# A change to a kernel

A Trainium2 kernel in raw Bass. Each change is traced through the code before it is run; then its result is given, and at the end why.

## The inputs

From the reference program:

~~~python
kernel_name = 'mk_macaron_d2_jaxref_r8_e0b0c8'
~~~

The reference program's inputs, by name, type and shape:

~~~text
L0_attn_x: float32 [4, 512, 128]
L0_attn_wq: float32 [128, 128]
L0_attn_wk: float32 [128, 128]
L0_attn_wv: float32 [128, 128]
L0_attn_out_w: float32 [128, 128]
L0_attn_out_b: float32 [128]
L0_ffn_q_node_w: float32 [15, 128]
L0_ffn_q_node_b: float32 [15]
L0_ffn_q_w1: float32 [16, 128, 64]
L0_ffn_q_b1: float32 [16, 64]
L0_ffn_q_w2: float32 [16, 64, 128]
L0_ffn_q_b2: float32 [16, 128]
L0_ffn_k_node_w: float32 [15, 128]
L0_ffn_k_node_b: float32 [15]
L0_ffn_k_w1: float32 [16, 128, 64]
L0_ffn_k_b1: float32 [16, 64]
L0_ffn_k_w2: float32 [16, 64, 128]
L0_ffn_k_b2: float32 [16, 128]
L0_ffn_v_node_w: float32 [15, 128]
L0_ffn_v_node_b: float32 [15]
L0_ffn_v_w1: float32 [16, 128, 64]
L0_ffn_v_b1: float32 [16, 64]
L0_ffn_v_w2: float32 [16, 64, 128]
L0_ffn_v_b2: float32 [16, 128]
L1_attn_norm_w: float32 [128]
L1_attn_W_in: float32 [128, 512]
L1_attn_conv_w: float32 [256, 4]
L1_attn_conv_b: float32 [256]
L1_attn_W_x: float32 [256, 96]
L1_attn_W_dt: float32 [64, 256]
L1_attn_b_dt: float32 [256]
L1_attn_A_log: float32 [256, 16]
L1_attn_D: float32 [256]
L1_attn_W_out: float32 [256, 128]
L1_ffn_gate_w: float32 [8, 128]
L1_ffn_gate_bias: float32 [8]
L1_ffn_w1: float32 [8, 256, 128]
L1_ffn_w2: float32 [8, 128, 256]
L1_ffn_w3: float32 [8, 256, 128]
L1_ffn_sw1: float32 [256, 128]
L1_ffn_sw2: float32 [128, 256]
L1_ffn_sw3: float32 [256, 128]
~~~

## The kernel

This version passes the check below. Parts that the changes do not touch are left out, as marked.

~~~python
from contextlib import ExitStack
import numpy as np
import concourse.bass as bass
from concourse import mybir
F32 = mybir.dt.float32
F32R = mybir.dt.float32r
BF16 = mybir.dt.bfloat16
ALU = mybir.AluOpType
ACT = mybir.ActivationFunctionType
AX_X = mybir.AxisListType.X
P = 128
T = 512
NT = T // P
BATCHES = 4
PAIRS = BATCHES // 2
LEAVES, LEAF_W, TREES = 16, 64, 3
M1 = LEAVES * LEAF_W // P
STEPS = TREES * M1
EXPERTS, MLPS = 8, 9
MSTEPS = MLPS * 2
HEADS, DH, SLOTS = 16, 8, 6
NSTATE, NHALF = 16, 2
EPS = 1e-5
LEAF_SCALE = float(np.float32(1.0) / np.sqrt(P).astype(np.float32))
HALF_ROOT = float(np.sqrt(np.float32(0.5)))
HEAD_SCALE = float(1.0 / np.sqrt(np.float32(DH)))
LAYERS = ["ffn", "mha", "ffn", "moe", "mamba", "moe"]
UNITS = [(kind, slot) for _ in range(PAIRS) for kind in LAYERS for slot in range(2)]
# ... lines 29 to 43 left out
    for step in range(NS2):
        at = [int(early + rate * (step + n)) for n in range(2)]
# ... lines 46 to 52 left out
HEADS_JOBS = [job for step in sorted(HEADS_PLAN) for job in HEADS_PLAN[step]]
DVE_STAGES = {0: "stats", 2: "rows", 4: "rms", 6: "low", 8: "first", 10: "second", 12: "third",
              14: "fourth", 15: "ranks", 16: "combine", 17: "row"}
POOL_STAGES = {0: "guess", 3: "rms", 8: "exp 0", 9: "exp 1", 10: "exp 2", 11: "exp 3"}
ACT_STAGES = {5: "high", 8: "exp 0"}
PE_STAGES = {4: "turn", 7: "first", 9: "second", 11: "third", 13: "fourth", 18: "weights"}
HEAD_DVE_STAGES = {0: "stats", 2: "rows", 6: "low", 7: "first", 9: "second", 10: "third", 11: "fourth", 12: "k first",
# ... lines 60 to 66 stand in the diff
SPLIT_AT.update({(1, i): 8 + n for n, i in enumerate((10, 12, 14))})
SMALL_AT = 8
MOE_LAG = 2
# ... lines 70 to 73 left out
HEAD_ROTATIONS = ["first", "second", "k first", "k second"]
HEAD_RESIDUALS = ["third", "fourth", "k rest", "k last"]
HEAD_LAG = 11
def stage_at(table, i, kind):
    late = ("turn", "high", "low")
    if kind == "mha" and table is not POOL_STAGES:
# ... lines 80 to 87 left out
class Signal:
    def __init__(self, sem, kind, per, step=1):
        self.sem, self.kind, self.per, self.step = sem, kind, per, step
        self.made = 0
    def by(self, instruction):
        self.made += 1
        instruction.then_inc(self.sem, self.step)
    def at(self, k, i):
        assert 0 <= k * self.per + i and i < self.per and k < COUNT[self.kind]
        return (k * self.per + i + 1) * self.step
    def whole(self):
        assert self.made == self.per * COUNT[self.kind], (self.made, self.per, self.kind)
def program(nc, A, out):
    with ExitStack() as ctx:
        def sb(name, shape, dt=F32, stack=ctx):
            return stack.enter_context(nc.sbuf_tensor(name, shape, dt))
        def sem(name):
            return ctx.enter_context(nc.semaphore(name))
        bank = ctx.enter_context(nc.psum_tensor("bank", [P, 8, T], F32))
        fw1 = [sb(f"fw1_{s}", [P, TREES, M1 * P], F32R) for s in "hl"]
        fw2 = [sb(f"fw2_{s}", [P, TREES, M1, P], F32R) for s in "hl"]
        mw = [sb(f"mw_{s}", [P, MLPS, 4, P], F32R) for s in "hl"]
        mw2 = sb("mw2", [P, MLPS, 2, P])
# ... lines 111 to 121 stand in the diff
        euler = sb("euler", [P, NT, EXPERTS])
        wx = sb("wx", [P, NHALF, 96])
        wdt = sb("wdt", [64, NHALF, P])
# ... lines 125 to 131 stand in the diff
        gate_b = sb("gate_b", [P, EXPERTS])
        tri = sb("tri", [P, EXPERTS, EXPERTS])
        ident = sb("ident", [P, P])
        cbf = sb("cbf", [P, 3, P], BF16)
        identb, mask_qk, mask_kq = cbf[:, 0, :], cbf[:, 1, :], cbf[:, 2, :]
        tree = sb("tree", [96, TREES, P], BF16)
        pick = sb("pick", [96, 32], BF16)
        X = sb("X", [P, BATCHES, NT, P])
        xn = sb("xn", [P, 2, NT, P])
        xT = [sb(f"xT_{s}", [P, 2, T], F32R) for s in "hl"]
        R = sb("R", [P, 2, TREES, T], BF16)
        xm = [R[:, p, 0:2, :].rearrange("p a t -> p (a t)").bitcast(F32).rearrange("p (t d) -> p t d", t=NT)
              for p in range(2)]
        cmp = [R[:, p, 1:3, :].rearrange("p a t -> p (a t)").bitcast(F32)
# ... lines 146 to 165 left out
        def split_dst(n, c):
            what = SPLITS[n]
            if what == "aw":
                return aw[c][:].rearrange("p n d -> p (n d)")
            if what == "win":
                return win[c][:].rearrange("p n d -> p (n d)")
            return mwf[c][:, what * MW1:(what + 1) * MW1]
        def split_src(n):
            return w_stage[:, n % 2, 0:5 * P if SPLITS[n] == "aw" else MW1]
        s = ExitStack()
        f_h = [sb(f"f_h{c}", [P, 4, T], F32R, s) for c in "hl"]
        f_q = [sb(f"f_q{c}", [P, T], F32R, s) for c in "hl"]
        f_k = [sb(f"f_k{c}", [P, T], F32R, s) for c in "hl"]
        f_vT = sb("f_vT", [P, T], F32, s)
        f_v = sb("f_v", [P, NT, P], F32, s)
        f_p = sb("f_p", [P, 2, T], F32, s)
# ... lines 182 to 189 stand in the diff
        m_t = sb("m_t", [P, 2, T], F32, s)
        m_h = sb("m_h", [P, 3, T], F32, s)
        m_yT = sb("m_yT", [P, T], F32, s)
        s.close()
        s = ExitStack()
        a_q = sb("a_q", [P, HEADS // 2, T], BF16, s)
# ... lines 196 to 207 stand in the diff
        a_mT = R[0:12, 1, 2]
        def a_rot(p):
            return [xn[:, b].rearrange("p t d -> p (t d)") for b in (p, 1 - p)]
# ... lines 211 to 224 left out
        n_mid = sb("n_mid", [96, T], BF16, s)
        s.close()
        n_cv = n_cor = n_hc
# ... lines 228 to 233 stand in the diff
            return signals[-1]
        early_in = sem("early_in")
        small_in = sem("small_in")
        bias_in = sem("bias_in")
        fw_in = [sem(f"fw_in_{n}") for n in range(2 * TREES)]
# ... lines 239 to 255 left out
        t_sc = sig("t_sc", "ffn", 1)
        t_bit = sig("t_bit", "ffn", 1)
        t_cnt = sig("t_cnt", "ffn", TREES)
        t_sel = sig("t_sel", "ffn", TREES)
        e_log = sig("e_log", "moe", 1)
        e_sub = sig("e_sub", "moe", 1)
        e_exp = sig("e_exp", "moe", NT)
# ... lines 263 to 269 stand in the diff
        f_evh = sig("f_evh", "ffn", TREES)
        f_evl = sig("f_evl", "ffn", 2)
        f_vtr = sig("f_vtr", "ffn", 1)
        f_vok = sig("f_vok", "ffn", 1)
        f_sco = sig("f_sco", "ffn", NT)
        f_max = sig("f_max", "ffn", NT)
        f_prob = sig("f_prob", "ffn", NT)
# ... lines 277 to 288 stand in the diff
        m_a = sig("m_a", "moe", MSTEPS)
        m_b = sig("m_b", "moe", MSTEPS)
# ... lines 291 to 298 left out
        a_proj = sig("a_proj", "mha", 4)
        a_took = sig("a_took", "mha", 4)
        a_vpr = sig("a_vpr", "mha", 1)
# ... lines 302 to 309 left out
        a_rld = sig("a_rld", "pair", 1, 16)
# ... lines 311 to 357 left out
        NU = len(UNITS)
# ... lines 359 to 382 left out
        def _(sp):
            def load(dst, src, signal):
                return sp.dma_start(dst, src).then_inc(signal, 16)
            def batch(b):
                load(X[:, b], A["x"][b].rearrange("t p d -> p t d"), x_in[b])
            def tree_weights(t, which):
                load(stage_fw[:, t, which, :], A[("fw1", "fw2")[which]][:, t * M1 * P:(t + 1) * M1 * P],
                     fw_in[2 * t + which])
            batch(0)
            for dst, name in ((col, "col"), (ident, "ident"), (tree, "tree")):
                load(dst[:], A[name], early_in)
# ... lines 394 to 400 stand in the diff
                for which in range(2):
                    tree_weights(t, which)
            small = [(t[:], name) for t, name in ((owT, "owT"), (wx, "wx"), (wdt, "wdt"), (wout, "wout"),
                                                  (amat, "a_log"), (gate_b, "gate_b"), (tri, "tri"),
                                                  (out_b, "out_b"), (cbf, "cbf"), (pick, "pick"), (mw2, "mw2"))]
            assert len(small) == NSMALL
            for dst, name in small:
                load(dst, A[name], small_in)
            for b in (2, 3):
                batch(b)
# ... lines 411 to 423 stand in the diff
                    else:
                        sp.wait_ge(a_s2.sem, a_s2.at(k - 1, NS2 - 1))
                    sp.wait_ge(a_wr.sem, a_wr.at(k, 11))
                    if k == 0:
                        sp.wait_ge(rows_in, 64)
                    for n in range(2):
                        pairs = slice(4 * n, 4 * n + 4)
                        a_ldq[n].by(sp.dma_start(a_q[:, pairs], stack_dram[0].rearrange("o r h t -> (o r) h t")[:, pairs]))
                        for odd in range(2):
                            a_ldk[n].by(sp.dma_start(a_k[64 * odd:64 * odd + 64, 8 * n + odd:8 * n + 8:2],
                                                     stack_dram[1, odd][:, pairs]))
                    for quad in range(QUADS):
                        sp.wait_ge(a_mok.sem, a_mok.at(k, quad))
                        a_mwr.by(sp.dma_start(max_dram[quad], a_mT))
                        sp.wait_ge(a_mwr.sem, a_mwr.at(k, quad))
                        for odd in range(2):
                            r = 64 * odd + MAX_ROW
                            a_mld[quad].by(sp.dma_start(a_q[r:r + 3, 2 * quad:2 * quad + 2],
# ... lines 442 to 449 stand in the diff
                            for odd in range(2):
                                src = a_parts[64 * odd:64 * odd + 64]
                                src = src[:, part:part + 1].to_broadcast([64, n, T]) if side == 0 else src[:, 0:n]
                                dst = stack_dram[side, odd, DH * slot:DH * (slot + n)]
                                a_wr.by(sp.dma_start(dst.rearrange("(c d) h t -> (d h) c t", c=n), src))
                if kind == "moe" and u % PER_PAIR >= PER_PAIR - 2:
                    if p == 1:
                        for n in range(2):
                            sp.wait_ge(m_res.sem, m_res.at(k - 1 + n, 0))
                            b = batch_of(u - 1 + n)
                            load(out[b].rearrange("t p d -> p t d"), X[:, b], x_out)
            sp.wait_ge(x_out, 16 * BATCHES)
        @block.gpsimd
        def _(pool):
            pool.memset(half[:], -0.5).then_inc(half_done, 1)
# ... lines 465 to 475 stand in the diff
            def prologue(u, stage):
                if u == NU:
                    return
                kind, p = UNITS[u]
                k = kth[u]
                if stage == "guess":
                    pool.wait_ge(g_var.sem, g_var.at(u, 0))
                    g_rsq.by(nc.gpsimd.tensor_tensor(y0, ve, half[:, :, 0], ALU.pow))
                if stage == "rms" and kind == "mamba":
                    pool.wait_ge(r_var.sem, r_var.at(k, 0))
                    r_rsq.by(nc.gpsimd.tensor_tensor(y0, ve, half[:, :, 0], ALU.pow))
                if stage in EXPS and kind == "moe" and UNITS[u - 1][0] == "moe":
                    t = EXPS.index(stage)
                    pool.wait_ge(e_sub.sem, e_sub.at(k, 0))
                    e_exp.by(nc.gpsimd.tensor_tensor(gexp[:, t], euler[:, t], glog[:, t], ALU.pow))
            def hand_over(u, i):
# ... lines 492 to 508 stand in the diff
                if kind == "mha":
                    if k % 2 == 0:
# ... lines 511 to 514 left out
                    prologue(u + 1, "guess")
                    if k % 2 == 0:
                        a_fill.by(nc.gpsimd.memset(a_v[:, :, :, DH:32], 1.0))
                if kind == "mamba":
# ... lines 519 to 522 left out
                    for n in range(2 * NSTATE):
# ... lines 524 to 528 left out
                        n_hcs.by(nc.gpsimd.tensor_tensor(n_hc[:, m, :], n_h[:, m, :], n_cs[:, n // 2 % 2, :],
                                                         ALU.mult))
                        if m == 1:
                            hand_over(u, n // 2)
                unit_end(pool, u)
# ... lines 534 to 540 stand in the diff
            def decay():
                act.activation(amat[:], amat[:], ACT.Exp).then_inc(amat_done, 1)
                act.wait_ge(amat_done, 1)
# ... lines 544 to 546 left out
            r_hi.by(act.activation(rw[0][:], stage_rw, ACT.Copy))
            tree_split(0, 0)
            act.wait_ge(bias_in, 32)
            bias_part(0, stage_b)
            act.wait_ge(b_lo.sem, b_lo.at(0, 0))
            bias_part(64, rest_b)
            def prologue(u, stage):
                if u == NU:
                    return
                kind, p = UNITS[u]
                k = kth[u]
                if stage == "high":
                    act.wait_ge(g_tr.sem, g_tr.at(u, 0))
                    g_xh.by(act.activation(xT[0][:, p, :], bank[:, 7, :], ACT.Copy,
                                           scale=norm_w if kind == "mamba" else 1.0))
                if stage == "exp 0" and kind == "moe" and UNITS[u - 1][0] != "moe":
                    act.wait_ge(e_sub.sem, e_sub.at(k, 0))
                    for t in range(NT):
                        e_exp.by(act.activation(gexp[:, t], glog[:, t], ACT.Exp))
                if stage in HEAD_PARTS and kind == "mha":
                    side, c = divmod(HEAD_PARTS.index(stage), 3)
                    if c == 0:
                        act.wait_ge(a_rotd.sem, a_rotd.at(k, side))
                    else:
                        act.wait_ge(a_res.sem, a_res.at(k, 2 * side + c - 1))
                    if side == 1 and c == 0:
                        act.wait_ge(a_wr.sem, a_wr.at(k, 5))
                    a_prt.by(act.activation(a_parts[:, c, :], a_rot(p)[0], ACT.Copy))
            def ffn(u, k):
# ... lines 576 to 585 stand in the diff
                        smalls(act)
                        decay()
                    if (k, i) in SPLIT_AT:
                        n = SPLIT_AT[k, i]
                        act.wait_ge(w_in[n % 2].sem, w_in[n % 2].at(0, n // 2))
                        w_hi.by(act.activation(split_dst(n, 0), split_src(n), ACT.Copy))
                    hand_over(u, i - FFN_LAG * p)
# ... lines 593 to 598 left out
                    if i in (11, 19):
                        t = (11, 19).index(i)
                        act.wait_ge(f_s2.sem, f_s2.at(k, M1 * t + M1 - 1))
# ... lines 602 to 606 left out
                act.wait_ge(f_s2.sem, f_s2.at(k, STEPS - 1))
# ... lines 608 to 615 left out
            def probs(k, qt):
# ... lines 617 to 619 left out
                f_prob.by(act.activation(f_p[:, qt % 2, :], bank[:, 5, :], ACT.Exp, bias=f_s[:, 1, qt:qt + 1],
                                         scale=LEAF_SCALE, accum_out=f_s[:, 2, qt:qt + 1]))
# ... lines 622 to 638 left out
            def mha(u, k):
# ... lines 640 to 709 left out
            def hand_over(u, i):
                if u + 1 < NU:
                    prologue(u + 1, stage_at(ACT_STAGES, i, UNITS[u + 1][0]))
            for stage in ACT_STAGES.values():
                prologue(0, stage)
            act.wait_ge(b_lo.sem, b_lo.at(0, 1))
            bias_part(96, rest_b)
            tree_split(0, 1)
            for u, (kind, p) in enumerate(UNITS):
                {"ffn": ffn, "moe": moe, "mha": mha, "mamba": mamba}[kind](u, kth[u])
                unit_end(act, u)
        @block.vector
        def _(dve):
# ... lines 723 to 729 stand in the diff
                                         fw_part(t, which, 0).bitcast(F32), ALU.subtract))
            def first_splits(stage):
                if stage == "stats":
                    dve.wait_ge(early_in, 16 * NEARLY)
                    dve.wait_ge(r_hi.sem, r_hi.at(0, 0))
                    V.tensor_tensor(rw[1][:], stage_rw, rw[0][:].bitcast(F32), ALU.subtract)
                if stage == "rows":
                    bias_rest(64, stage_b, 0)
                if stage == "rms":
                    tree_split(0, 0)
                if stage == "low":
                    bias_rest(96, rest_b, 1)
                if stage == "first":
                    tree_split(0, 1)
            steps = [0]
            def step(ins):
                steps[0] += 1
                ins.then_inc(dve_step, 1)
                dve.wait_ge(dve_step, steps[0])
# ... lines 749 to 753 left out
            def stats(src):
                for t in range(NT):
                    ins = V.bn_stats(st[:, t, :], src[:, t, :])
                step(ins)
                for t in range(NT):
                    ins = V.bn_aggr(mv[:, t, :], st[:, t, :])
                step(ins)
            def prologue(u, stage):
# ... lines 762 to 771 left out
                if stage == "rows":
# ... lines 773 to 775 left out
                    for t in range(NT):
                        ins = V.tensor_scalar(xn[:, p, t, :], X[:, batch_of(u), t, :], mv[:, t, 0:1], rstd[:, t:t + 1],
# ... lines 778 to 786 left out
                if stage == "rms" and kind == "mamba":
# ... lines 788 to 790 left out
                    for t in range(NT):
                        ins = V.tensor_scalar(xm[p][:, t, :], xn[:, p, t, :], rstd[:, t:t + 1], None, ALU.mult)
                    g_xn.by(ins)
                if stage == "low":
                    dve.wait_ge(g_xh.sem, g_xh.at(u, 0))
                    g_xl.by(V.scalar_tensor_tensor(xT[1][:, p, :], bank[:, 7, :], norm_w if kind == "mamba" else 1.0,
                                                   xT[0][:, p, :].bitcast(F32), ALU.mult, ALU.subtract))
                if kind == "ffn":
                    if stage == "first":
                        dve.wait_ge(t_sc.sem, t_sc.at(k, 0))
                        t_bit.by(V.tensor_scalar(dbit[:], bank[0:96, 7, :], node_b[0:96], 0.0, ALU.add, ALU.is_ge))
# ... lines 802 to 808 stand in the diff
                    if stage in HEAD_RESIDUALS:
                        residual(k, p, *divmod(HEAD_RESIDUALS.index(stage), 2))
                if kind == "moe":
                    if stage == "first":
# ... lines 813 to 815 left out
                        e_sub.by(V.tensor_tensor(glog, raw, per_token(gmax), ALU.subtract))
# ... lines 817 to 833 left out
            def ranks(cmp):
# ... lines 835 to 839 left out
                step(V.tensor_tensor(cmp[:, 1], cmp[:, 1], tri[:].unsqueeze(1).to_broadcast(full), ALU.mult))
                step(V.tensor_tensor(cmp[:, 0], cmp[:, 0], cmp[:, 1], ALU.add))
                step(V.tensor_reduce(grank, cmp[:, 0], AX_X, ALU.add))
            def combine():
                step(V.scalar_tensor_tensor(gcmb, grank, 1.5, gsc, ALU.is_lt, ALU.mult))
                step(V.tensor_copy(cparts[:, :, 0:8], gcmb))
                step(V.tensor_tensor(gr1, gcmb, cparts[:, :, 0:8], ALU.subtract))
                step(V.tensor_copy(cparts[:, :, 32:40], gr1))
                step(V.tensor_tensor(gr2, gr1, cparts[:, :, 32:40], ALU.subtract))
                e_prt.by(V.tensor_copy(cparts[:, :, 64:72], gr2))
            def add_rows(b, src, scale=1.0):
# ... lines 851 to 859 stand in the diff
                        smalls(dve)
                    if i >= 1 and (k, i - 1) in SPLIT_AT:
# ... lines 862 to 869 left out
                    hand_over(u, i - FFN_LAG * p)
                    if i in (11, 19):
                        t = (11, 19).index(i)
# ... lines 873 to 884 left out
            def low_part(n):
                dve.wait_ge(w_hi.sem, w_hi.at(0, n))
                w_lo.by(V.tensor_tensor(split_dst(n, 1), split_src(n), split_dst(n, 0).bitcast(F32), ALU.subtract))
# ... lines 888 to 890 left out
            def weighted(k, b):
                dve.wait_ge(f_prob.sem, f_prob.at(k, 3))
                step(V.reciprocal(f_s[:, 3, :], f_s[:, 2, :]))
                step(V.tensor_scalar(f_s[:, 4, :], f_s[:, 3, :], 0.5, None, ALU.mult))
                dve.wait_ge(f_pv.sem, f_pv.at(k, NT - 1))
# ... lines 896 to 902 stand in the diff
                f_max.by(V.tensor_scalar(f_s[:, 1, qt:qt + 1], f_s[:, 0, qt:qt + 1], -LEAF_SCALE, None, ALU.mult))
            def moe(u, k, p):
                for i in range(MSTEPS):
# ... lines 906 to 910 left out
                    if e < EXPERTS:
                        m_ts.by(V.tensor_tensor(m_t[:, i % 2, :], m_sl[:, i % 2, :], bank[:, 2 + i % 2, :], ALU.mult))
                        dve.wait_ge(m_ts.sem, m_ts.at(k, i))
                        dve.wait_ge(m_cr.sem, m_cr.at(k, e))
                        m_hs.by(V.tensor_tensor(m_h[:, i % 3, :], m_t[:, i % 2, :], bank[:, 4 + e % 2, :], ALU.mult))
# ... lines 916 to 926 left out
            def mha(u, k, p):
# ... lines 928 to 945 left out
            def normalise(k, g):
# ... lines 947 to 949 left out
                src = bank[:, job_bank(HEADS_JOBS.index(("rows", g))), :].rearrange("p (t c w) -> p t c w", t=NT, c=4)
# ... lines 951 to 954 left out
            def rotate(k, p, side, c):
                dve.wait_ge(a_rld.sem, a_rld.at(k // 2, 0))
# ... lines 957 to 968 left out
            def head_job(k, job, n):
                if job == "rows":
                    normalise(k, n)
                if job == "slot":
# ... lines 973 to 975 left out
                    src = bank[:, job_bank(HEADS_JOBS.index((job, n))), 0:nh * w].rearrange("p (h w) -> p h w", w=w)
# ... lines 977 to 986 left out
            def mamba(u, k, p):
# ... lines 988 to 993 left out
                for c in range(1, 4):
                    ins = V.scalar_tensor_tensor(n_cv[:, 0, :], n_xp[:, 0, c:c + T], conv_w[:, 0, c:c + 1],
# ... lines 996 to 1055 left out
        def _(pe):
            mm = nc.tensor.matmul
            pe.wait_ge(early_in, 16 * NEARLY)
            def product(dst, w, x, start=True, stop=True):
                mm(dst, w[0], x[0], start=start, stop=False)
                mm(dst, w[0], x[1], start=False, stop=False)
                return mm(dst, w[1], x[0], start=False, stop=stop)
            def xs(p):
                return [xT[0][:, p, :], xT[1][:, p, :]]
            def rows(dst, src, idn):
                for t in range(NT):
                    ins = nc.tensor.transpose(dst(t), src(t), idn)
# ... lines 1068 to 1070 left out
            def prologue(u, stage):
                if u == NU:
                    return
                kind, p = UNITS[u]
                k = kth[u]
                if stage == "turn":
                    pe.wait_ge(g_xn.sem, g_xn.at(u, 0))
                    src = xm[p] if kind == "mamba" else xn[:, p]
                    g_tr.by(rows(lambda t: bank[:, 7, t * P:(t + 1) * P], lambda t: src[:, t, :], ident[:]))
                if kind == "ffn":
                    if stage == "first":
                        pe.wait_ge(g_xl.sem, g_xl.at(u, 0))
                        t_sc.by(product(bank[0:96, 7, :], [rw[0][:, 0:96], rw[1][:, 0:96]], xs(p)))
                    if stage == "second":
                        pe.wait_ge(t_bit.sem, t_bit.at(k, 0))
                        t_cnt.by(mm(bank[:, 7, :], tree[:, 0, :], dbit[:], start=True, stop=True))
                    if stage in ("third", "fourth"):
                        t = ("third", "fourth").index(stage) + 1
                        pe.wait_ge(t_sel.sem, t_sel.at(k, t - 1))
                        t_cnt.by(mm(bank[:, 7, :], tree[:, t, :], dbit[:], start=True, stop=True))
                if kind == "mha" and stage in HEAD_ROTATIONS:
                    n = HEAD_ROTATIONS.index(stage)
                    if n == 0:
                        pe.wait_ge(w_lo.sem, w_lo.at(0, SPLITS.index("aw")))
                        pe.wait_ge(g_xl.sem, g_xl.at(u, 0))
                    else:
                        pe.wait_ge(a_took.sem, a_took.at(k, n - 1))
                    a_proj.by(product(bank[:, 7, :], [aw[c][:, n, :] for c in range(2)], xs(p)))
                if kind == "moe":
                    if stage == "first":
                        pe.wait_ge(g_xl.sem, g_xl.at(u, 0))
                        for t in range(NT):
                            x = [xT[c][:, p, t * P:(t + 1) * P] for c in range(2)]
                            ins = product(bank[:, 7, t * EXPERTS:(t + 1) * EXPERTS], x,
                                          [rw[0][:, 96:104], rw[1][:, 96:104]])
                        e_log.by(ins)
                    if stage == "weights":
                        pe.wait_ge(e_prt.sem, e_prt.at(k, 0))
                        tr = bank[0:96, 7, 0:T // 2].bitcast(BF16)
                        e_tr.by(rows(lambda t: tr[:, t * P:(t + 1) * P], lambda t: cparts[:, t, :], identb))
            def ready(u):
                kind, p = UNITS[u]
                pe.wait_ge(g_xl.sem, g_xl.at(u, 0))
            def ffn(u, k, p):
# ... lines 1115 to 1140 stand in the diff
                            pe.wait_ge(fw_lo.sem, fw_lo.at(0, 2 * t + 1))
                        if m == 0:
                            mm(acc, b2w[:, t, :], R[:, p, t, :], start=True, stop=False)
                        f_s2.by(product(acc, [fw2[c][:, t, m, :] for c in range(2)],
                                        [f_h[c][:, i2 % 4, :] for c in range(2)], start=False, stop=m == M1 - 1))
                    if p == 1 and i < FFN_LAG + 1:
                        attend(k - 1, ATTEND_AT.get(i, ()))
                    hand_over(u, i - FFN_LAG * p)
# ... lines 1149 to 1174 left out
            def weigh(k, qt):
                pe.wait_ge(f_pok.sem, f_pok.at(k, qt))
                pe.wait_ge(f_vok.sem, f_vok.at(k, 0))
                for kt in range(NT):
                    ins = mm(bank[:, 4, qt * P:(qt + 1) * P], f_pT[:, kt, qt * P:(qt + 1) * P], f_v[:, kt, :],
                             start=kt == 0, stop=kt == NT - 1)
                f_pv.by(ins)
            def moe(u, k, p):
                x = xs(p)
                ready(u)
                if k == 0:
                    pe.wait_ge(w_lo.sem, w_lo.at(0, len(SPLITS) - 1))
                for i in range(MSTEPS + 2):
# ... lines 1188 to 1202 left out
                    if i >= 2:
                        i2 = i - 2
                        e, m = divmod(i2, 2)
                        pe.wait_ge(m_hs.sem, m_hs.at(k, i2))
# ... lines 1207 to 1218 left out
            def mha(u, k, p):
                x = xs(p)
                ready(u)
                for t in range(NT):
                    ins = product(bank[:, 6, t * P:(t + 1) * P], [xT[c][:, p, t * P:(t + 1) * P] for c in range(2)],
# ... lines 1224 to 1231 left out
                for s_ in range(NS2 + 3):
                    if s_ < NS2:
# ... lines 1234 to 1239 left out
                        for n in range(2):
# ... lines 1241 to 1244 left out
                            ins = mm(bank[:, b, 0:P], identb, mask_kq, start=False, stop=True)
# ... lines 1246 to 1248 left out
                    if s_ >= 3 and s_ % 2 == 1:
# ... lines 1250 to 1257 left out
                        for c in range(4):
                            ring = (2 * q_ + c // 2) % 4
                            ins = mm(bank[32 * c:32 * c + 32, 6, kt * P:T], a_v[:, kt, 4 * g + c, :],
# ... lines 1261 to 1268 left out
                for t in range(NT):
                    ins = mm(bank[:, 2, t * P:(t + 1) * P], a_o[:, t * P:(t + 1) * P], owT[:], start=True, stop=True)
# ... lines 1271 to 1281 left out
            def head_job(k, job, n):
# ... lines 1283 to 1285 left out
                if job == "slot":
# ... lines 1287 to 1290 left out
                    for c in range(nh):
# ... lines 1292 to 1294 left out
                        ins = mm(bank[:, b, c * w + qt * P:(c + 1) * w], identb, mask_qk, start=False, stop=True)
# ... lines 1296 to 1303 left out
            def mamba(u, k, p):
# ... lines 1305 to 1310 left out
                for c in range(4):
                    ins = mm(bank[:, 5, :], taps[:, c, :], n_xp[:, 1, c:c + T], start=c == 0, stop=c == 3)
                n_cvp.by(ins)
                for m in range(2):
                    pe.wait_ge(n_sil.sem, n_sil.at(k, 2 + m))
                    ins = mm(bank[0:96, 4, :], wx[:, m, :], n_xc[:, m, :], start=m == 0, stop=m == 1)
# ... lines 1317 to 1341 left out
                for t in range(NT):
                    for m in range(2):
                        ins = mm(bank[:, 6, t * P:(t + 1) * P], n_db[:, m, t * P:(t + 1) * P], wout[:, m, :],
# ... lines 1345 to 1356 left out
def constants():
    f, half = np.float32, P // 2
# ... lines 1359 to 1362 left out
    rope = np.stack([np.concatenate([cos, cos]), np.concatenate([-sin, sin])], 1)
    eye = np.eye(P, dtype=f)
# ... lines 1365 to 1368 left out
    depth = LEAVES.bit_length() - 1
    path[LEAVES - 1] = -depth
    for leaf in range(LEAVES):
        node = leaf + LEAVES - 1
        while node:
            up = (node - 1) // 2
            path[up, leaf] = 1 if node == 2 * up + 2 else -1
            path[LEAVES - 1, leaf] += node == 2 * up + 1
            node = up
    tree = np.zeros((96, TREES, P), f)
    thr = np.full(P, -0.5, f)
    thr[0:32] = 0.5
    for t in range(TREES):
# ... lines 1382 to 1390 stand in the diff
    tri = np.broadcast_to(np.tril(np.ones((EXPERTS, EXPERTS), f), -1), (P, EXPERTS, EXPERTS))
    bf = np.dtype("bfloat16")
    def parts(v):
        got = []
        for _ in range(3):
            got.append(v.astype(bf).astype(f))
            v = v - got[-1]
        return got
    slopes = np.array([2.0 ** (-8.0 * (i + 1) / HEADS) for i in range(HEADS)], f)
    q_rows, k_rows = np.zeros((2, 16, HEADS, T), f)
    k_rows[0:3] = 1
    even = pos - pos % 2
    for n, part in enumerate(parts(slopes)):
        for c, v in enumerate((even, pos - even)):
            q_rows[3 + 2 * n + c] = part[:, None]
            k_rows[3 + 2 * n + c] = v[None, :]
    for n, part in enumerate(parts(-slopes[:, None] * pos[None, :])):
        q_rows[9 + n] = part
        k_rows[9 + n] = 1
    def by_parity(rows):
# ... lines 1411 to 1420 stand in the diff
        return np.zeros(shape, f)
    d = dict(const)
    d["rope"] = const["rope"][by_dim]
    d["x"] = a["L0_attn_x"].reshape(BATCHES, NT, P, P)
    fw1, fw2, bias = zeros(P, TREES, M1 * P), zeros(P, TREES, M1, P), const["bias"]
    rw, col = zeros(P, 96 + EXPERTS), zeros(P, 20)
    for t, n in enumerate("qkv"):
        fw1[:, t] = a[f"L0_ffn_{n}_w1"].transpose(1, 0, 2).reshape(P, -1)
        fw2[:, t] = a[f"L0_ffn_{n}_w2"].reshape(M1, P, P).transpose(1, 0, 2)
# ... lines 1430 to 1438 stand in the diff
        w1, w2, w3 = (a[f"L1_ffn_w{n}"][e] if e < EXPERTS else a[f"L1_ffn_sw{n}"] for n in (1, 2, 3))
        mw[:, e, 0:2] = w1.T.reshape(P, 2, P)
        mw[:, e, 2:4] = w3.T.reshape(P, 2, P)
        mw2[:, e] = w2.T.reshape(2, P, P).transpose(1, 0, 2)
    wq, wk, wv = (a[f"L0_attn_w{n}"].T for n in "qkv")
    d["aw"] = np.stack([wq[:, by_dim], np.roll(wq, P // 2, 1)[:, by_dim], wk[:, by_dim],
                        np.roll(wk, P // 2, 1)[:, by_dim], wv], 1)
    d["owT"] = a["L0_attn_out_w"].T
    d["out_b"] = np.broadcast_to(a["L0_attn_out_b"], (P, P))
    d["win"] = a["L1_attn_W_in"].reshape(P, 4, P)
    d["wx"] = a["L1_attn_W_x"].reshape(NHALF, P, 96).transpose(1, 0, 2)
# ... lines 1450 to 1456 stand in the diff
    d["gate_b"] = np.broadcast_to(a["L1_ffn_gate_bias"], (P, EXPERTS))
    d.update(fw1=fw1.reshape(P, -1), fw2=fw2.reshape(P, -1), bias=bias, rw=rw, col=col, mw=mw.reshape(P, -1), mw2=mw2)
    d["aw"], d["win"] = d["aw"].reshape(P, -1), d["win"].reshape(P, -1)
# ... lines 1460 to 1475 left out
~~~

## The check

Each version is built for the chip and then run in the instruction-level simulator with its race detector on. The run must end, and the outputs must be finite and agree with the reference within bounds. A version can fail by a data race, a semaphore race, a deadlock, NaN or inf, wrong values, a read of memory that it has not written, or a refusal by the build. The simulator fills memory that was never written with NaN and refuses most reads of bytes that still belong to an earlier tile.

## Change 1, to the kernel above

~~~diff
--- before.py
+++ after.py
@@ -60,7 +60,8 @@
                    14: "k second", 15: "k rest", 16: "k last"}
 HEAD_ACT_STAGES = {5: "high", 10: "q 0", 11: "q 1", 12: "q 2", 15: "k 0", 16: "k 1", 17: "k 2"}
 HEAD_PE_STAGES = {4: "turn", 7: "first", 9: "second", 12: "k first", 14: "k second"}
-FFN_LAG = 7
+FFN_LAG, FFN_TRAIL = 7, 4
+MASK_RING, Z_RING = 4, 3
 TREE_SPLIT_AT = {0: (1, 0), 2: (1, 1), 4: (2, 0), 6: (2, 1)}
 SPLITS = ["aw"] + list(range(MLPS)) + ["win"]
 SPLIT_AT = {(0, i): n for n, i in enumerate(range(8, 24, 2))}
@@ -111,11 +112,8 @@
         aw = [sb(f"aw_{s}", [P, 5, P], F32R) for s in "hl"]
         win = [sb(f"win_{s}", [P, 4, P], F32R) for s in "hl"]
         rw = [sb(f"rw_{s}", [P, 96 + EXPERTS], F32R) for s in "hl"]
-        b1w = sb("b1w", [P, TREES, M1 * P], BF16)
-        parts_b = sb("parts_b", [P, TREES * (LEAF_W + P)], BF16)
-        b1c = parts_b[:, 0:TREES * LEAF_W].rearrange("p (t h) -> p t h", t=TREES)
-        b2w = parts_b[:, TREES * LEAF_W:].rearrange("p (t n) -> p t n", t=TREES)
-        block_of = sb("block_of", [P, LEAVES], BF16)
+        b2w = sb("b2w", [P, TREES, P], BF16)
+        b1 = sb("b1", [P, STEPS])
         owT = sb("owT", [P, P])
         out_b = sb("out_b", [P, P])
         half = sb("half", [P, NT, EXPERTS])
@@ -125,7 +123,7 @@
         wout = sb("wout", [P, NHALF, P])
         taps = sb("taps", [P, 4, P])
         col = sb("col", [P, 20])
-        leaf_thr, node_b, norm_w = (col[:, i:i + 1] for i in range(3))
+        leaf_thr, node_b, norm_w, leaf_scale = (col[:, i:i + 1] for i in range(4))
         conv_w = col[:, 5:13].rearrange("p (m c) -> p m c", m=NHALF)
         conv_b, b_dt, d_skip = col[:, 13:15], col[:, 15:17], col[:, 17:19]
         amat = sb("amat", [P, NHALF, NSTATE])
@@ -182,8 +180,10 @@
         f_pT = sb("f_pT", [P, NT, T], F32, s)
         f_s = sb("f_s", [P, 5, NT], F32, s)
         w_stage = sb("w_stage", [P, 2, 5 * P], F32, s)
-        stage_b = sb("stage_b", [P, TREES * (LEAF_W + P)], F32, s)
-        rest_b = sb("rest_b", [P, TREES * (LEAF_W + P)], F32, s)
+        f_mask = sb("f_mask", [P, MASK_RING, T], BF16, s)
+        f_z = sb("f_z", [P, Z_RING, T], F32, s)
+        stage_b = sb("stage_b", [P, TREES, P], F32, s)
+        rest_b = sb("rest_b", [P, TREES, P], F32, s)
         s.close()
         s = ExitStack()
         m_sl = sb("m_sl", [P, 2, T], F32, s)
@@ -196,12 +196,13 @@
         a_k = sb("a_k", [P, HEADS, T], BF16, s)
         a_v = sb("a_v", [P, NT, HEADS, 32], F32, s)
         a_p = sb("a_p", [P, 4, 2, T], F32, s)
-        rope = sb("rope", [P, 2, T], F32, s)
         a_o = sb("a_o", [P, T], F32, s)
         a_mx = sb("a_mx", [P, QUADS, NT, 4], F32, s)
         a_mr = sb("a_mr", [P, NT, 4], F32, s)
         a_mp = sb("a_mp", [P, QUADS, NT, 3, 4], BF16, s)
         a_rec = sb("a_rec", [P, NT, 4], F32, s)
+        sb("rope_gap", [P, 512], F32, s)
+        rope = sb("rope", [P, 2, T], F32, s)
         s.close()
         a_parts = R[:, 0]
         a_rows = R[:, 1, 0:2].rearrange("p a t -> p (a t)").bitcast(F32).rearrange("p (t f) -> p t f", t=NT)
@@ -228,6 +229,7 @@
         n_abs, n_u, n_ln, n_sq, n_pos = n_db, n_h, n_da, n_cs, n_dtx
         stack_dram = nc.dram_tensor("stack_dram", [2, 2, P // 2, HEADS // 2, T], BF16, kind="Internal").ap()
         max_dram = nc.dram_tensor("max_dram", [QUADS, 12, T], BF16, kind="Internal").ap()
+        mask_dram = nc.dram_tensor("mask_dram", [2, TREES, LEAVES, T], BF16, kind="Internal").ap()
         signals = []
         def sig(name, kind, per, step=1):
             signals.append(Signal(sem(name), kind, per, step))
@@ -263,7 +265,11 @@
         e_prt = sig("e_prt", "moe", 1)
         e_tr = sig("e_tr", "moe", 1)
         e_row = sig("e_row", "moe", 1)
+        f_mwr = [sig(f"f_mwr_{t}", "ffn", 1, 16) for t in range(TREES)]
+        f_mld = [sig(f"f_mld_{n}", "ffn", STEPS // MASK_RING, 16 * 2) for n in range(MASK_RING // 2)]
         f_s1 = sig("f_s1", "ffn", STEPS)
+        f_zs = sig("f_zs", "ffn", STEPS)
+        f_rl = sig("f_rl", "ffn", STEPS)
         f_hi = sig("f_hi", "ffn", STEPS)
         f_lo = sig("f_lo", "ffn", STEPS)
         f_s2 = sig("f_s2", "ffn", STEPS)
@@ -277,12 +283,12 @@
         f_ptr = sig("f_ptr", "ffn", NT)
         f_pok = sig("f_pok", "ffn", NT)
         f_pv = sig("f_pv", "ffn", NT)
+        f_wtd = sig("f_wtd", "ffn", 1)
         r_hi = sig("r_hi", "once", 1)
         fw_hi = sig("fw_hi", "once", 2 * TREES)
         fw_lo = sig("fw_lo", "once", 2 * TREES)
         b_hi = sig("b_hi", "once", 3)
         b_lo = sig("b_lo", "once", 2)
-        b_exp = sig("b_exp", "once", TREES)
         w_in = [sig(f"w_in_{n}", "once", len(SPLITS[n::2]), 16) for n in range(2)]
         w_hi = sig("w_hi", "once", len(SPLITS))
         w_lo = sig("w_lo", "once", len(SPLITS))
@@ -394,7 +400,7 @@
             load(stage_rw, A["rw"], early_in)
             tree_weights(0, 0)
             load(stage_b[:], A["bias"], bias_in)
-            load(block_of[:], A["block_of"], bias_in)
+            load(b1[:], A["b1"], bias_in)
             tree_weights(0, 1)
             batch(1)
             for t in range(1, TREES):
@@ -411,13 +417,44 @@
             for side, name in enumerate(("q_rows", "k_rows")):
                 for odd in range(2):
                     load(stack_dram[side, odd, MAX_ROW:], A[name][:, odd], rows_in)
-            for n, what in enumerate(SPLITS):
+            def split_load(n):
                 if n >= 2:
                     sp.wait_ge(w_lo.sem, w_lo.at(0, n - 2))
+                what = SPLITS[n]
                 src = A[what] if isinstance(what, str) else A["mw"][:, what * MW1:(what + 1) * MW1]
                 w_in[n % 2].by(sp.dma_start(split_src(n), src))
+            def masks(k, p, j):
+                at = 2 * j
+                if at >= MASK_RING:
+                    sp.wait_ge(f_zs.sem, f_zs.at(k, at - MASK_RING + 1))
+                elif k >= 1:
+                    sp.wait_ge(f_zs.sem, f_zs.at(k - 1, STEPS + at - MASK_RING + 1))
+                t, m = divmod(at, M1)
+                ring = at % MASK_RING
+                for half in range(2):
+                    sp.dma_start(f_mask[64 * half:64 * half + 64, ring:ring + 2, :],
+                                 mask_dram[p, t, 2 * m + half:2 * m + half + 3:2].unsqueeze(0).to_broadcast([64, 2, T])) \
+                        .then_inc(f_mld[ring // 2].sem, 16)
+                f_mld[ring // 2].made += 1
             for u, (kind, p) in enumerate(UNITS):
                 k = kth[u]
+                to_heads = kind == "ffn" and u + 1 < NU and UNITS[u + 1][0] == "mha"
+                if kind == "ffn":
+                    if to_heads:
+                        a_rld.by(sp.dma_start(rope[:], A["rope"]))
+                    for t in range(TREES):
+                        sp.wait_ge(t_sel.sem, t_sel.at(k, t))
+                        f_mwr[t].by(sp.dma_start(mask_dram[p, t], R[0:LEAVES, p, t, :]))
+                    for j in range(STEPS // 2):
+                        sp.wait_ge(f_mwr[2 * j // M1].sem, f_mwr[2 * j // M1].at(k, 0))
+                        masks(k, p, j)
+                        if k == 0 and j == 4:
+                            for n in range(2):
+                                split_load(n)
+                        if k == 0 and j >= 6:
+                            split_load(j - 4)
+                        if k == 1 and j in (1, 2, 6):
+                            split_load((1, 2, 6).index(j) + 8)
                 if kind == "mha":
                     if k % 2 == 0:
                         sp.wait_ge(unit_done, done_before(u))
@@ -442,8 +479,6 @@
                                                   max_dram[quad].rearrange("(c h o) t -> o c h t", c=3, o=2)[odd]))
                 if u + 1 < NU and UNITS[u + 1][0] == "mha":
                     k = kth[u + 1]
-                    if k % 2 == 0:
-                        a_rld.by(sp.dma_start(rope[:], A["rope"]))
                     for side in range(2):
                         sp.wait_ge(a_prt.sem, a_prt.at(k, 3 * side + 2))
                         for slot, n, part in PART_RUNS:
@@ -465,11 +500,6 @@
             pool.memset(euler[:], float(np.exp(np.float32(1.0))))
             pool.memset(cparts[:], 0.0).then_inc(init_done, 1)
             pool.wait_ge(half_done, 1)
-            def expand(t):
-                b_exp.by(nc.gpsimd.tensor_tensor(
-                    b1w[:, t].rearrange("p (l h) -> p l h", l=LEAVES),
-                    b1c[:, t:t + 1, :].to_broadcast([P, LEAVES, LEAF_W]),
-                    block_of[:].unsqueeze(2).to_broadcast([P, LEAVES, LEAF_W]), ALU.mult))
             def tap(c):
                 nc.gpsimd.tensor_scalar(taps[:, c, :], ident[:], conv_w[:, 1, c:c + 1], None, ALU.mult) \
                     .then_inc(taps_done, 1)
@@ -492,17 +522,18 @@
                 if u + 1 < NU:
                     prologue(u + 1, stage_at(POOL_STAGES, i, UNITS[u + 1][0]))
             prologue(0, "guess")
-            pool.wait_ge(bias_in, 32)
-            pool.wait_ge(b_hi.sem, b_hi.at(0, 2))
-            for t in range(TREES):
-                expand(t)
             pool.wait_ge(early_in, 16 * NEARLY)
             for c in range(4):
                 tap(c)
             for u, (kind, p) in enumerate(UNITS):
                 k = kth[u]
                 if kind == "ffn":
-                    prologue(u + 1, "guess")
+                    for i in range(STEPS):
+                        pool.wait_ge(f_rl.sem, f_rl.at(k, i))
+                        f_lo.by(nc.gpsimd.tensor_tensor(f_h[1][:, i % 4, :], f_z[:, i % Z_RING, :],
+                                                        f_h[0][:, i % 4, :].bitcast(F32), ALU.subtract))
+                        if i == FFN_LAG * p + 1:
+                            prologue(u + 1, "guess")
                 if kind == "moe":
                     for i in range(MSTEPS):
                         hand_over(u, i - MOE_LAG * p)
@@ -534,7 +565,7 @@
         @block.scalar
         def _(act):
             def bias_part(first, src):
-                b_hi.by(act.activation(parts_b[first:P], src[first:P], ACT.Copy))
+                b_hi.by(act.activation(b2w[first:P], src[first:P], ACT.Copy))
             def tree_split(t, which):
                 act.wait_ge(fw_in[2 * t + which], 16)
                 fw_hi.by(act.activation(fw_part(t, which, 0), stage_fw[:, t, which, :], ACT.Copy))
@@ -576,10 +607,11 @@
                 p = UNITS[u][1]
                 for i in range(STEPS + 1):
                     if i < STEPS:
-                        act.wait_ge(f_s1.sem, f_s1.at(k, i))
+                        act.wait_ge(f_zs.sem, f_zs.at(k, i))
                         if i >= 4 or p == 1:
                             act.wait_ge(f_s2.sem, f_s2.at(k, i - 4))
-                        f_hi.by(act.activation(f_h[0][:, i % 4, :], bank[:, i % 3, :], ACT.Relu))
+                        f_hi.by(act.activation(f_h[0][:, i % 4, :], f_z[:, i % Z_RING, :], ACT.Relu))
+                        f_rl.by(act.activation(f_z[:, i % Z_RING, :], f_z[:, i % Z_RING, :], ACT.Relu))
                     if k == 0 and i in TREE_SPLIT_AT:
                         tree_split(*TREE_SPLIT_AT[i])
                     if k == 0 and i == SMALL_AT:
@@ -723,7 +755,7 @@
             V = nc.vector
             def bias_rest(first, src, n):
                 dve.wait_ge(b_hi.sem, b_hi.at(0, n))
-                b_lo.by(V.tensor_tensor(rest_b[first:P], src[first:P], parts_b[first:P], ALU.subtract))
+                b_lo.by(V.tensor_tensor(rest_b[first:P], src[first:P], b2w[first:P], ALU.subtract))
             def tree_split(t, which):
                 dve.wait_ge(fw_hi.sem, fw_hi.at(0, 2 * t + which))
                 fw_lo.by(V.tensor_tensor(fw_part(t, which, 1), stage_fw[:, t, which, :],
@@ -802,7 +834,7 @@
                     if stage in ("second", "third", "fourth"):
                         t = ("second", "third", "fourth").index(stage)
                         dve.wait_ge(t_cnt.sem, t_cnt.at(k, t))
-                        t_sel.by(V.tensor_scalar(R[:, p, t, :], bank[:, 7, :], leaf_thr, None, ALU.is_ge))
+                        t_sel.by(V.tensor_scalar(R[:, p, t, :], bank[:, 7, :], leaf_thr, leaf_scale, ALU.is_ge, ALU.mult))
                 if kind == "mha":
                     if stage in HEAD_ROTATIONS:
                         rotate(k, p, *divmod(HEAD_ROTATIONS.index(stage), 2))
@@ -851,9 +883,14 @@
                 return V.scalar_tensor_tensor(flat(X[:, b]), src, scale, flat(X[:, b]), ALU.mult, ALU.add)
             def ffn(u, k, p):
                 for i in range(STEPS):
-                    dve.wait_ge(f_hi.sem, f_hi.at(k, i))
-                    f_lo.by(V.scalar_tensor_tensor(f_h[1][:, i % 4, :], bank[:, i % 3, :], 0.0,
-                                                   f_h[0][:, i % 4, :].bitcast(F32), ALU.max, ALU.subtract))
+                    dve.wait_ge(f_s1.sem, f_s1.at(k, i))
+                    dve.wait_ge(f_mld[i // 2 % 2].sem, f_mld[i // 2 % 2].at(k, i // MASK_RING))
+                    if k == 0 and i == 0:
+                        dve.wait_ge(bias_in, 32)
+                    if i >= Z_RING or p == 1:
+                        dve.wait_ge(f_lo.sem, f_lo.at(k, i - Z_RING))
+                    f_zs.by(V.scalar_tensor_tensor(f_z[:, i % Z_RING, :], bank[:, i % 3, :], b1[:, i:i + 1],
+                                                   f_mask[:, i % MASK_RING, :], ALU.add, ALU.add))
                     if k == 0 and i - 1 in TREE_SPLIT_AT:
                         tree_split(*TREE_SPLIT_AT[i - 1])
                     if k == 0 and i == SMALL_AT:
@@ -896,7 +933,8 @@
                 for qt in range(NT):
                     ins = V.scalar_tensor_tensor(X[:, b, qt, :], bank[:, 4, qt * P:(qt + 1) * P], f_s[:, 4, qt:qt + 1],
                                                  X[:, b, qt, :], ALU.mult, ALU.add)
-                step(ins)
+                f_wtd.by(ins)
+                dve.wait_ge(f_wtd.sem, f_wtd.at(k, 0))
             def score_max(k, qt):
                 dve.wait_ge(f_sco.sem, f_sco.at(k, qt))
                 step(V.tensor_reduce(f_s[:, 0, qt:qt + 1], bank[:, 5, :], AX_X, ALU.max))
@@ -1115,26 +1153,28 @@
                 x = xs(p)
                 ready(u)
                 pe.wait_ge(t_sel.sem, t_sel.at(k, TREES - 1))
-                for i in range(STEPS + 2):
+                for i in range(STEPS + FFN_TRAIL):
                     if i < STEPS:
                         t, m = divmod(i, M1)
                         b = bank[:, i % 3, :]
                         if i >= 3 or p == 1:
-                            pe.wait_ge(f_lo.sem, f_lo.at(k, i - 3))
+                            pe.wait_ge(f_zs.sem, f_zs.at(k, i - 3))
                         if k == 0 and m == 0:
                             pe.wait_ge(fw_lo.sem, fw_lo.at(0, 2 * t))
-                            pe.wait_ge(b_exp.sem, b_exp.at(0, t))
                         if k == 0 and i == SMALL_AT:
                             smalls(pe)
-                        product(b, [fw1[c][:, t, m * P:(m + 1) * P] for c in range(2)], x, stop=False)
-                        f_s1.by(mm(b, b1w[:, t, m * P:(m + 1) * P], R[:, p, t, :], start=False, stop=True))
-                    if i >= 2:
-                        i2 = i - 2
+                        f_s1.by(product(b, [fw1[c][:, t, m * P:(m + 1) * P] for c in range(2)], x))
+                    if i >= FFN_TRAIL:
+                        i2 = i - FFN_TRAIL
                         t, m = divmod(i2, M1)
                         acc = bank[:, 3 + t % 2, :]
                         pe.wait_ge(f_lo.sem, f_lo.at(k, i2))
                         if i2 == 2 * M1:
                             pe.wait_ge(f_evl.sem, f_evl.at(k, 0))
+                        if i2 == M1 and p == 1:
+                            pe.wait_ge(f_wtd.sem, f_wtd.at(k - 1, 0))
+                        if k == 0 and i2 == 0:
+                            pe.wait_ge(b_hi.sem, b_hi.at(0, 2))
                         if i2 == 0 and p == 1:
                             pe.wait_ge(f_vok.sem, f_vok.at(k - 1, 0))
                         if k == 0 and m == 0:
@@ -1382,9 +1422,9 @@
         tree[32 * t:32 * t + LEAVES, t, 0:LEAVES] = -path
         for c in range(1, 4):
             tree[32 * t:32 * t + LEAVES, t, 32 * c:32 * c + LEAVES] = path
-    big = np.zeros((P, TREES * (LEAF_W + P)), f)
-    big[0:LEAVES, 0:TREES * LEAF_W] = -2.0 ** 100
-    block_of = np.tile(np.eye(32, LEAVES, dtype=f), (4, 1))
+    big = np.zeros((P, TREES, P), f)
+    scale = np.ones(P, f)
+    scale[0:32] = -2.0 ** 100
     pick = np.zeros((96, 32), f)
     for c in range(3):
         pick[32 * c:32 * c + 32] = np.eye(32, dtype=f)
@@ -1411,10 +1451,9 @@
         return rows.reshape(16, HEADS // 2, 2, T).transpose(0, 2, 1, 3).astype(bf)
     return {"rope": rope, "ident": eye, "tri": tri,
             "cbf": np.stack([eye, mask_qk, mask_kq], 1).astype(bf), "tree": tree.astype(bf), "bias": big,
-            "block_of": block_of.astype(bf),
-            "pick": pick.astype(bf), "q_rows": by_parity(q_rows), "k_rows": by_parity(k_rows)}, thr
+            "pick": pick.astype(bf), "q_rows": by_parity(q_rows), "k_rows": by_parity(k_rows)}, thr, scale
 def layouts(a):
-    const, thr = constants()
+    const, thr, scale = constants()
     by_dim = np.arange(P).reshape(HEADS // 2, 2, DH).transpose(1, 2, 0).reshape(-1)
     f = np.float32
     def zeros(*shape):
@@ -1430,9 +1469,9 @@
         rw[:, 32 * t:32 * t + LEAVES - 1] = a[f"L0_ffn_{n}_node_w"].T
         col[32 * t:32 * t + LEAVES - 1, 1] = a[f"L0_ffn_{n}_node_b"]
         for c in range(1, 4):
-            bias[32 * c:32 * c + LEAVES, t * LEAF_W:(t + 1) * LEAF_W] = a[f"L0_ffn_{n}_b1"]
-            at = TREES * LEAF_W + t * P
-            bias[32 * c:32 * c + LEAVES, at:at + P] = a[f"L0_ffn_{n}_b2"]
+            bias[32 * c:32 * c + LEAVES, t] = a[f"L0_ffn_{n}_b2"]
+        d[f"b1_{n}"] = a[f"L0_ffn_{n}_b1"].reshape(M1, P).T
+    d["b1"] = np.concatenate([d.pop(f"b1_{n}") for n in "qkv"], 1)
     rw[:, 96:] = a["L1_ffn_gate_w"].T
     mw, mw2 = zeros(P, MLPS, 4, P), zeros(P, MLPS, 2, P)
     for e in range(MLPS):
@@ -1450,7 +1489,7 @@
     d["wdt"] = a["L1_attn_W_dt"].reshape(64, NHALF, P)
     d["wout"] = a["L1_attn_W_out"].reshape(NHALF, P, P).transpose(1, 0, 2)
     d["a_log"] = a["L1_attn_A_log"].reshape(NHALF, P, NSTATE).transpose(1, 0, 2)
-    col[:, 0], col[:, 2] = thr, a["L1_attn_norm_w"]
+    col[:, 0], col[:, 2], col[:, 3] = thr, a["L1_attn_norm_w"], scale
     col[:, 5:13] = a["L1_attn_conv_w"].reshape(NHALF, P, 4).transpose(1, 0, 2).reshape(P, 8)
     for at, name in ((13, "conv_b"), (15, "b_dt"), (17, "D")):
         col[:, at:at + 2] = a[f"L1_attn_{name}"].reshape(NHALF, P).T
~~~

### Trace

1. Hunks in order.
 - Constants: `FFN_TRAIL = 4`, `MASK_RING = 4`, `Z_RING = 3`.
 - Resident tiles: `b1w`, `parts_b` and `block_of` go; `b2w` and `b1` are new; `leaf_scale` is `col` column 3.
 - Overlay "f": `f_mask` and `f_z` added, `stage_b` and `rest_b` shrunk. Overlay "a": `rope` moves behind `a_rec` and a 512-float gap.
 - DRAM: `mask_dram`. Signals: `f_mwr`, `f_mld`, `f_zs`, `f_rl`, `f_wtd` added; `b_exp` removed.
 - SP: `b1` load, `split_load`, `masks`, and the rope load moved to the start of the preceding ffn unit.
 - Pool: `expand` removed, `f_lo` moved here. ACT: Relu now reads `f_z`, with a second in-place Relu. DVE: `f_zs` reads banks 0-2 and writes `f_z`; `t_sel` is scaled; `f_wtd`.
 - PE: mask matmul removed, trail 4, new waits. Host: `scale`, `b1`, `b2` layouts.

2. Mask values and indices. `tree` columns 0:16 yield the indicator, scaled by -2^100 on partitions 0:32 and by 1 elsewhere. The `b2w` rows 0:32 are zero, so that matmul gains zero. For `at = 2*j`, m is 0, 2, 4 or 6. At m=6, half=1 the slice `13:16:2` gives leaves 13 and 15, in bounds. Steps m and m+1 need leaves 2m+half and 2m+2+half, which match. `b1` column 8t+m is added per partition. The arithmetic closes.

3. `f_mld` counts. j=0,2,..,10 use ring 0 and j=1,3,..,11 use ring 2: six each, equal to 24//4, with two increments of 16 per step of 32. Step i waits on `f_mld[i//2%2]` index i//4; i=0 wants 32, i=23 wants entry 5 of the odd signal. A reload at j=2 waits `f_zs` index 1, which follows DVE's own wait for the earlier fill. At k>=1, j=0 waits index 21 of k-1 and j=1 waits 23. No two fills share a count.

4. Is there a cycle through `split_load`? At k=0, j=6 it waits `w_lo` 0, made at DVE step 9, whose masks came at j=4. At j=11 it waits `w_lo` 5, made at step 19, masks from j=9. PE step i2 runs at i2+4 and waits `f_lo` i2; ACT step i waits `f_s2` i-4, PE trip i, while PE trip i waits `f_zs` i-3. Each chain points backwards, so none hangs.

5. `f_z` users. DVE writes slot i%3 after `f_lo` i-3. ACT reads it after `f_zs`, then rewrites it with Relu; `f_rl` releases Pool. The two ACT instructions touch the same bytes: the first reads them, the second reads and rewrites them in place, elementwise, with no wait between. Pool subtracts two SBUF operands, legal for GpSimd, and no PSUM is involved. PE bank i%3 is released by `f_zs`. `f_h[1]` slot i%4 is rewritten after `f_rl` i, which ACT issues after `f_s2` i-4. These close, the two ACT instructions likely.

6. `b2w` is written by `bias_part` at 0, 64 and 96; PE waits `b_hi` index 2. `b1` is covered by `bias_in` at 32 on DVE. The removed `b_exp` has no remaining reader. `f_wtd` replaces a step, with its own wait. Closed.

7. The overlays share one base, since `s.close()` frees each before the next. Bytes of "f" per partition: `f_h` 16384, `f_q` 4096 (20480), `f_k` 4096 (24576), `f_vT` 2048, `f_v` 2048 (28672), `f_p` 4096 (32768), `f_pT` 8192 (40960), `f_s` 80 (41040), `w_stage` 5120 (46160). `f_mask` 4096 occupies 46160 to 50256. `f_z` 6144 occupies 50256 to 56400, so slot 2 is 54352 to 56400. Padding of small tiles would only push these up a little.

8. Bytes of "a": `a_q` 8192, `a_k` 16384 (24576), `a_v` 8192 (32768), `a_p` 16384 (49152), `a_o` 2048 (51200), `a_mx` 256, `a_mr` 64, `a_mp` 384, `a_rec` 64 (51968), gap 2048 (54016), `rope` 4096 (58112). QUADS is 4, as `a_q[r:r+3, 2*quad:2*quad+2]` over eight pairs shows. So `rope` covers 54016 to 58112 and meets `f_z`: the tail of slot 1 and all of slot 2.

9. Is the rope load ordered against `f_z`? At u=1 SP runs `a_rld.by(sp.dma_start(rope[:], A["rope"]))` before any wait of that unit. SP's last `f_zs` wait in unit 0 is j=11, index 22-4+1 = 19. DVE still writes `f_z` slot 2 at steps 20 and 23 and in every third step of unit 1. Nothing in DVE's waits before steps 20 and 23 of unit 0 names `a_rld`. The DMA write and the DVE, ACT and Pool accesses of the same bytes are unordered. If the DMA lands first, `f_z` overwrites rope before or while `rotate` reads it; if later, the hidden values are damaged. The removed position, after the units' split waits, had no `f_z` to meet.

10. A second place: `f_mask` 46160 to 50256 meets `a_p` slot 3 (45056 to 49152) and `a_o`. For the first ffn after mha, SP waits `t_sel` of the new unit, made in the prologue during the mha unit, plus `f_zs` of the long-finished ffn. No printed SP wait covers the end of mha before `masks`. The exact hand-over trips are left out, but the prologue belongs to the previous unit's body, so this load can also hit live attention tiles.

11. `mask_dram[p, t]` reuse: the next write follows a later `t_sel`, behind DVE steps that waited for the previous fills. Closed.

12. Weighing: semaphore counts, shapes and mask arithmetic hold. The rope load over live `f_z` happens in unit 1 on every schedule, without an ordering edge, before wrong values could reach an output. The forecast is a data race between the rope DMA and the `f_z` accesses, with the mask fill over attention tiles as a later second one.

Verdict before the run: it fails with a data race (chance of passing: 10 in 100).

### Result

The version failed with a data race.

~~~text
RaceCondition: Single-core race (core 0)
WRITE(rope) without proper synchronization with prior op READ(f_z) which is Pool instruction #34, but this WRITE is only synchronized with Pool instructions through #31. The current op is SDMA packets on HWDGE queue of SP (qSPDynamicHW) engines 0,1,2,3,4,5,6,7,8,9,10,11,12,13,14,15 (#66 on engine 0).
Prior Instruction I-767 :  PL TensorTensor wait:S[f_rl]>=20 out=[dt.float32r@f_hl_set+1536:[[2048, 128], [1, 512]]] in=[dt.float32@f_z_set+512:[[1536, 128], [1, 512]], dt.float32@f_hh_set+1536:[[2048, 128], [1, 512]]] op=AluOpType.subtract  update:S[f_lo]++1
Current Instruction I-149 :  SP DMACopy out=[dt.float32@rope_set:[[1024, 128], [1, 1024]]] in=[dt.float32@in_rope_dram_set:[[1024, 128], [1, 1024]]] queue=qSPDynamicHW mode=Copy oob_is_err=True cce_op=AluOpType.bypass single_packet=False ant_dge_precooked=True  update:S[a_rld]+=16
~~~

## Trying a fix

Step 9 found it: Pool #34, waiting `f_rl` 20, reads `f_z+512`, slot 1, for step 19, while SP knows Pool through #31. A 512-float `rope_gap` is too short; rope must clear `f_z`. Step 10's mask fill likewise needs the preceding unit's end.

~~~diff
--- before.py
+++ after.py
@@ -202,5 +202,5 @@
         a_mp = sb("a_mp", [P, QUADS, NT, 3, 4], BF16, s)
         a_rec = sb("a_rec", [P, NT, 4], F32, s)
-        sb("rope_gap", [P, 512], F32, s)
+        sb("rope_gap", [P, 1120], F32, s)
         rope = sb("rope", [P, 2, T], F32, s)
         s.close()
@@ -441,4 +441,6 @@
                 to_heads = kind == "ffn" and u + 1 < NU and UNITS[u + 1][0] == "mha"
                 if kind == "ffn":
+                    if p == 0 and k >= 1:
+                        sp.wait_ge(unit_done, done_before(u))
                     if to_heads:
                         a_rld.by(sp.dma_start(rope[:], A["rope"]))
~~~

Rope moves to 56448, past `f_z` at 56400, and meets only `stage_b` and `rest_b`, whose readers finish before the `f_zs` that SP has waited for. The overlay ends at 60544, about 1,060 bytes above the old end of "f", which probably fits. The added wait keeps masks off `a_p`; finishing the previous unit needs nothing SP issues later. Left-out barrier lines and faults hidden behind this early race remain the risk. Chance of passing: 77 in 100.

The patched version passed the check.

The passing run confirms that rope no longer collides with `f_z` and that the larger overlay fits; the patched version was not run on a chip. The gap cures the reported race. The `unit_done` wait, whose need rests on left-out lines, was not tested alone. Placed before the `mask_dram` copies, it holds those back too, giving up their overlap with the previous unit. In unit 12 the unit before gives no need for it: the moe tiles end at byte 16384, below `f_mask`. How far the mamba tiles reach is in left-out lines.

## Why change 1 failed

A DMA's write must be ordered after every earlier read and write of the same bytes by a compute engine, by a direct wait or through a chain of waits or explicit drains, also when the two tiles have different names. SP's last waits before the rope load reach Pool's step 16 through DVE's `f_zs` step 19, and Pool's step 19 still reads slot 1 of `f_z`. Before the change, overlay "f" had no `f_z`, and rope met only the start-up tile `rest_b`. A chip would be harmed too: later `f_z` writes would overwrite `rope` anyway.

The trace in hindsight. The forecast was right and by the real cause. Steps 7 to 9 decided it: the byte totals, the last `f_zs` index 19, and the rope load ahead of any wait. Step 9 stressed DVE's later writes, while the reported pair is the Pool read of slot 1; it listed Pool among the accesses. Step 10's second fault, mask fills over `a_p` and `a_o`, leaned on left-out hand-over trips and was never reported; the patched version guards against it with a wait, so its pass does not show whether it would have occurred. The passing run also supports the counts of steps 3 and 4 and the in-place Relu of step 5 in the simulator.

To carry over. When a load into one overlay is moved ahead into a unit that uses another overlay, add up both layouts in bytes and compare the load's range, slot by slot, with every buffer still in use. Earlier compute-engine accesses of those bytes must be ordered before the load by what the issuing queue has waited for or explicitly drained, directly or through other engines. No other write may reach those bytes before the last reader of the loaded data.
